# A change to a kernel

A Trainium2 kernel in raw Bass. Each change is traced through the code before it is run; then its result is given, and at the end why.

## The inputs

From the reference program:

~~~python
kernel_name = 'mk_flamingo_gated_d1_seqx_r2_c07e27'
~~~

The reference program's inputs, by name, type and shape:

~~~text
x: float32 [32, 100, 512]
ctx_1024: float32 [32, 722, 512]
g_xattn: float32 [1]
g_ffn: float32 [1]
L0_xattn_wq: float32 [512, 512]
L0_xattn_bq: float32 [512]
L0_xattn_wk: float32 [512, 512]
L0_xattn_bk: float32 [512]
L0_xattn_wv: float32 [512, 512]
L0_xattn_bv: float32 [512]
L0_xattn_wo: float32 [512, 512]
L0_xattn_bo: float32 [512]
L0_ffn_g_info: float32 [12, 2, 512]
L0_ffn_W_qkv: float32 [512, 1536]
L0_ffn_W_proj: float32 [512, 512]
L0_ffn_b_proj: float32 [512]
~~~

## The kernel

This version passes the check below. Parts that the changes do not touch are left out, as marked.

~~~python
from contextlib import ExitStack
import numpy as np
import concourse.bass as bass
from concourse import mybir
F32 = mybir.dt.float32
F32R = mybir.dt.float32r
ALU = mybir.AluOpType
ACT = mybir.ActivationFunctionType
AX = mybir.AxisListType
P = 128
B, S, D = 32, 100, 512
C = 722
H, HD = 16, 32
KT = D // P
HPT = P // HD
REG = 5
ROWS = B * S
# ... lines 18 to 32 left out
    def sb(self, name, shape, dt=F32):
        return self.ctx.enter_context(self.nc.sbuf_tensor(self.prefix + name, shape, dt))
# ... lines 35 to 46 left out
def three_products(pe, out, left_hi, left_lo, right_hi, right_lo, first, last):
    pe.matmul(out, left_hi, right_hi, start=first, stop=False)
    pe.matmul(out, left_hi, right_lo, start=False, stop=False)
    return pe.matmul(out, left_lo, right_hi, start=False, stop=last)
# ... lines 51 to 62 left out
class CrossWeights:
    def __init__(self, nc, ctx):
        m = Memory(nc, ctx, "w_")
        self.hi = [m.sb(f"{name}_hi", [P, KT, D], F32R) for name in ("wk", "wv")]
        self.lo = [m.sb(f"{name}_lo", [P, KT, D], F32R) for name in ("wk", "wv")]
# ... lines 68 to 73 left out
GROUPS = B // GB
# ... lines 75 to 77 left out
def stage_queries(nc, shared, cross_w, x, wq, bq, ident_dram, q_parts, context, wk, wv, bk, neg_ident_dram):
    with ExitStack() as ctx:
# ... lines 80 to 82 left out
        w_hi, w_lo = m.sb("w_hi", [P, KT, D], F32R), m.sb("w_lo", [P, KT, D], F32R)
# ... lines 84 to 97 left out
        turned, product = bank[:4], bank[4:]
        wq_in, bias_in, w_split = m.sem("wq_in"), m.sem("bias_in"), m.sem("w_split")
# ... lines 100 to 113 left out
        def _(sp):
# ... lines 115 to 129 left out
            def store(g):
                sp.wait_ge(q_hi_ready, g * KT + KT)
                sp.wait_ge(q_lo_ready, g * KT + KT)
                for part, tile in enumerate((q_hi[g % 2], q_lo[g % 2])):
                    dst = q_parts[part].rearrange("(k p) n -> p k n", p=P)
                    sp.dma_start(dst[:, :, g * GS:(g + 1) * GS], f32(tile[:])).then_inc(stored[g % 2], 16)
# ... lines 136 to 146 left out
            for g in range(GROUPS - 1):
                if g + ROW_BUFS < GROUPS:
                    load(g + ROW_BUFS)
                store(g)
# ... lines 151 to 154 left out
        def _(pool):
            for n in range(2):
# ... lines 157 to 159 left out
                pool.tensor_tensor(cross_w.lo[n][:], cross_raw[n][:], cross_w.hi[n][:], ALU.subtract
                                   ).then_inc(cross_w.lo_done, 1)
            pool.wait_ge(cross_w.lo_done, 2)
            for k in range(KT):
                pool.wait_ge(cross_w.ct_hi_done, k + 1)
                pool.tensor_tensor(cross_w.ct_lo[:, k, :], shared.columns[:, k, :], cross_w.ct_hi[:, k, :],
                                   ALU.subtract).then_inc(cross_w.ct_lo_done, 1)
        @block.vector
        def _(dve):
            dve.memset(eps[:], EPS).then_inc(eps_set, 1)
            STEPS = GB + GB
            def statistics(g):
                at = g % 2
# ... lines 173 to 175 left out
                for r in range(GB):
                    if g == 0:
                        dve.wait_ge(first_in[r], 16)
                    step.done(dve.bn_stats(stats[at][:, r, :], rows[g % ROW_BUFS][:, r, :]))
                step.wait(dve)
                dve.sem_inc(stats_seen, 1)
                for r in range(GB):
                    step.done(dve.bn_aggr(moments[at][:, r, :], stats[at][:, r, :]))
            def normalise(g):
                at = g % 2
                dve.wait_ge(act_std, g + 1)
                dve.reciprocal(rstd[at][:], std[at][:]).then_inc(rstd_ready, 1)
# ... lines 188 to 190 left out
                for r in range(GB):
                    last = dve.tensor_scalar(normed[at][:, r, :], rows[g % ROW_BUFS][:, r, :], moments[at][:, r, 0:1],
                                             rstd[at][:, r:r + 1], ALU.subtract, ALU.mult)
                last.then_inc(normed_ready, 1)
            def split_rows(g):
                for k in range(KT):
                    dve.wait_ge(xt_hi_ready, g * KT + k + 1)
                    dve.tensor_tensor(xt_lo[g % 2][:, k, :], turned[k][:, 0:GS], xt_hi[g % 2][:, k, :],
                                      ALU.subtract).then_inc(xt_lo_ready, 1)
            def split_queries(g):
                for k in range(KT):
                    dve.wait_ge(q_hi_ready, g * KT + k + 1)
                    dve.scalar_tensor_tensor(q_lo[g % 2][:, k, :], product[k][:, 0:GS], bias[:, k:k + 1],
                                             q_hi[g % 2][:, k, :], ALU.add, ALU.subtract).then_inc(q_lo_ready, 1)
            statistics(0)
            normalise(0)
            dve.wait_ge(w_split, 1)
            dve.tensor_tensor(w_lo[:], w_raw[:], w_hi[:], ALU.subtract).then_inc(w_split, 1)
# ... lines 209 to 224 left out
        def _(act):
# ... lines 226 to 233 left out
            def split_rows(g):
                for k in range(KT):
                    act.wait_ge(turned_ready, g * KT + k + 1)
                    act.activation(xt_hi[g % 2][:, k, :], turned[k][:, 0:GS], ACT.Copy).then_inc(xt_hi_ready, 1)
# ... lines 238 to 244 left out
            def split_cross(n):
                act.wait_ge(cross_in[n], 16)
                act.activation(cross_w.hi[n][:], cross_raw[n][:], ACT.Copy).then_inc(cross_w.hi_done, 1)
# ... lines 248 to 254 left out
            act.activation(w_hi[:], w_raw[:], ACT.Copy).then_inc(w_split, 1)
# ... lines 256 to 272 left out
        def _(pe):
            pe.wait_ge(shared.ident_in, 16)
            def turn(g):
                pe.wait_ge(normed_ready, g + 1)
                for k in range(KT):
                    for r in range(GB):
                        last = pe.transpose(turned[k][:, r * S:(r + 1) * S],
                                            normed[g % 2][:, r, k * P:(k + 1) * P], ident[0:S, 0:S])
                    last.then_inc(turned_ready, 1)
            def project(g):
                pe.wait_ge(xt_lo_ready, g * KT + KT)
                for n in range(KT):
                    if g:
                        pe.wait_ge(q_lo_ready, (g - 1) * KT + n + 1)
                    for k in range(KT):
                        cols = slice(n * P, (n + 1) * P)
                        last = three_products(pe, product[n][:, 0:GS], w_hi[:, k, cols], w_lo[:, k, cols],
                                              xt_hi[g % 2][:, k, :], xt_lo[g % 2][:, k, :], k == 0, k == KT - 1)
                    last.then_inc(product_ready, 1)
            turn(0)
            pe.wait_ge(w_split, 2)
            project(0)
            pe.wait_ge(xt_lo_ready, KT)
            turn(1)
            for g in range(1, GROUPS):
# ... lines 298 to 300 left out
                project(g)
# ... lines 302 to 308 left out
VW = 2 * HD + 2
HG = 2
PR = 3
V_PARTS, K_PARTS = 4, 2
V_HELD = 4
PARTS = {"values": V_PARTS, "keys": K_PARTS}
def front_plan():
    plan, peaks = [], 0
    parts = [(t, p) for t in range(CT) for p in range(V_PARTS)]
    spread = len(parts) - V_HELD
    for n, (t, p) in enumerate(parts[:spread]):
        plan.append(("values", t, p))
        if p == V_PARTS - 1 and t < KT:
            plan.append(("split", t, 0))
        while peaks < H and peaks * spread < n * H:
            plan.append(("peak", peaks, 0))
            peaks += 1
            if peaks % HPT == 2 and peaks > HPT:
                plan.append(("shift", peaks // HPT - 1, 0))
    plan += [("peak", n, 0) for n in range(peaks, H)]
    held = [("values", t, p) for t, p in parts[spread:]]
    return plan + held[:2] + [("scores", 0, 0)] + held[2:] + [("shift", KT - 1, 0)]
KEY_WORK = [("keys", n, p) for n in range(2 * KT) for p in range(K_PARTS)]
WORK_AFTER = (1, 1, 1, 1, 1, 1, 0, 1, 1, 1, 0, 1, 1, 1, 1, 1, 1, 1)
def batch_plan(with_next):
    plan = [piece for piece in front_plan() if with_next or piece[0] != "split"]
# ... lines 335 to 345 stand in the diff
def work_use(kind, index, b):
    if kind == "values":
        return index, A_FIRST + b * A_USES + index
    return (index, index) if b is None else (CT + index, A_FIRST + b * A_USES + CT + index)
def stage_cross(nc, shared, cross_w, context, q_parts, mix_parts, prob_sums, wo):
    with ExitStack() as ctx:
        m = Memory(nc, ctx, "c_")
        ident, columns, columns_in = shared.ident, shared.columns, shared.columns_in
        (wk_hi, wv_hi), (wk_lo, wv_lo) = cross_w.hi, cross_w.lo
        neg_ident, key_bias = cross_w.neg_ident, cross_w.key_bias
        ct_hi = [cross_w.ct_hi, m.sb("ct_hi1", [P, KT, C], F32R)]
        ct_lo = [cross_w.ct_lo, m.sb("ct_lo1", [P, KT, C], F32R)]
        k_hi = [m.sb(f"k_hi{i}", [P, C], F32R) for i in range(2)]
        k_lo = [m.sb(f"k_lo{i}", [P, C], F32R) for i in range(2)]
        k_stack = m.sb("k_stack", [SROWS, H, C], F32R)
        q_stack = m.sb("q_stack", [SROWS, H, S], F32R)
        v = m.sb("v", [P, CT, H, VW], F32R)
        peak = m.sb("peak", [S, H])
        prob = [m.sb(f"prob{i}", [P, CT, S]) for i in range(2)]
        parted = [m.sb(f"parted{i}", [P, CT, 2, S], F32R) for i in range(PR)]
        mixed = m.sb("mixed", [VW, H, S])
        work = [m.ps(f"work{i}", [P, 512]) for i in range(2)]
        pair = [m.ps(f"pair{i}", [P, 2, 512]) for i in range(2)]
        mix = [m.ps(f"mix{i}", [P, 512]) for i in range(2)]
        shift_bank = mix[0][:, HG * 2 * S:HG * 2 * S + S]
        consts_in = cross_w.consts_in
        cleared, padded = m.sem("cleared"), m.sem("padded")
        ct_hi_done, ct_lo_done = cross_w.ct_hi_done, cross_w.ct_lo_done
        q_in = [m.sem(f"q_in{half}") for half in range(2)]
# ... lines 375 to 378 left out
        scores_full, exp_hi_done, exp_done = m.sem("scores_full"), m.sem("exp_hi_done"), m.sem("exp_done")
# ... lines 380 to 382 left out
        def all_batches(engine, body):
            for b in range(B):
                body(b, b % 2, b < B - 1, b == 0)
        def c_rows(t):
            return P if t < CT - 1 else C_LAST
        def stack_queries(engine, b, half):
            heads = slice(half * H // 2, (half + 1) * H // 2)
            for n, part in enumerate((0, 0, 1)):
                src = q_parts[part].rearrange("(h d) n -> d h n", d=HD)[:, heads, bass.ds(b * S, S)]
                engine.dma_start(f32(q_stack[n * HD:(n + 1) * HD, heads, :]), src).then_inc(q_in[half], 16)
        @block.sync
        def _(sp):
# ... lines 395 to 399 left out
            def store_mix(b):
                sp.wait_ge(mixed_done, (b + 1) * (H // HG))
                for n in range(2):
                    dst = mix_parts[n].rearrange("(h d) n -> d h n", d=HD)[:, :, bass.ds(b * S, S)]
                    sp.dma_start(dst, mixed[n * HD:(n + 1) * HD, :, :]).then_inc(stored, 16)
                sp.dma_start(prob_sums.rearrange("(a h) n -> a h n", a=1)[:, :, bass.ds(b * S, S)],
                             mixed[2 * HD:2 * HD + 1, :, :]).then_inc(stored, 16)
            for half in range(2):
                stack_queries(sp, 0, half)
# ... lines 409 to 422 left out
            with sp.Fori(0, B - 2) as b:
                body(b)
            sp.wait_ge(ct_lo_done, B * KT)
            shared.load_wo(sp, wo)
            body(B - 2, False)
            store_mix(B - 1)
            sp.wait_ge(stored, 48 * B)
        @block.gpsimd
        def _(pool):
            def split_columns(b, odd):
                for k in range(KT):
                    pool.wait_ge(ct_hi_done, b * KT + k + 1)
                    pool.tensor_tensor(ct_lo[odd][:, k, :], columns[:, k, :], ct_hi[odd][:, k, :], ALU.subtract
# ... lines 436 to 443 left out
            with pool.Fori(0, B // 2 - 1) as u:
                split_columns(u * 2 + 1, 1)
                split_columns(u * 2 + 2, 0)
            split_columns(B - 1, 1)
        @block.scalar
        def _(act):
            act.wait_ge(consts_in, 32)
            def emit(kind, i, part, b, odd, with_next=False):
# ... lines 452 to 457 left out
                elif kind in ("values", "keys"):
# ... lines 459 to 465 left out
                    else:
                        n, half = divmod(i, 2)
                        if half == 0 and not (b is None and n < 2):
                            before = (n + 2) % KT
                            times = 0 if b is None else b + 1
                            act.wait_ge(k_in[before], (times + (1 if n >= 2 else 0)) * 16 * 3 * HPT)
                        cols = HALVES[half]
# ... lines 473 to 475 left out
                elif kind == "scores":
# ... lines 477 to 484 left out
                    act.activation(prob[i % 2][:, :, :].rearrange("p (a t) s -> p a t s", a=2), logits,
                                   ACT.Exp).then_inc(exp_done, 1)
# ... lines 487 to 491 left out
            def body(b, odd, with_next, first=False):
# ... lines 493 to 496 left out
        def _(dve):
# ... lines 498 to 500 left out
            def emit(kind, i, part, b, stored_before=True):
                if part < PARTS.get(kind, 1) - 1:
                    return
                if kind in ("values", "keys"):
# ... lines 505 to 507 left out
                    if kind == "values":
                        r = c_rows(i)
                        ins = dve.tensor_tensor(v[0:r, i, :, HD:2 * HD],
                                                bank[0:r, :].rearrange("p (h d) -> p h d", d=HD),
                                                v[0:r, i, :, 0:HD], ALU.subtract)
                    else:
                        n, half = divmod(i, 2)
                        cols = HALVES[half]
                        ins = dve.scalar_tensor_tensor(k_lo[n % 2][:, cols], bank[:, 0:cols.stop - cols.start],
                                                       key_bias[:, n:n + 1], k_hi[n % 2][:, cols],
                                                       ALU.add, ALU.subtract)
# ... lines 519 to 529 left out
                elif kind == "scores":
                    dve.wait_ge(exp_done, b * H + i + 1)
# ... lines 532 to 534 left out
                    dve.tensor_tensor(p[:, :, 1, :], prob[i % 2][:], p[:, :, 0, :], ALU.subtract
                                      ).then_inc(p_lo_done, 1)
                elif kind == "mix" and i % HG == HG - 1:
# ... lines 538 to 541 left out
                    dve.tensor_reduce(mixed[:, g * HG:(g + 1) * HG, :],
                                      mix[g % 2][0:VW, 0:HG * 2 * S].rearrange("p (h a s) -> p h s a", a=2, s=S),
# ... lines 544 to 547 left out
            def body(b, odd, with_next, first=False):
                for kind, i, part in batch_plan(with_next):
                    emit(kind, i, part, b, not first)
            all_batches(dve, body)
        @block.tensor
        def _(pe):
            def emit(kind, i, part, b, odd):
                if kind in ("values", "keys"):
                    local, use = work_use(kind, i, b)
                    bank = work[local % 2]
                    if part == 0 and not (b is None and local < 2):
                        pe.wait_ge(work_lo, use - 1)
                        pe.wait_ge(work_hi, use - 1)
                    if kind == "keys":
                        n, half = divmod(i, 2)
                        cols = HALVES[half]
                        of_next = 1 - odd
                        if i == 0:
                            after = 0 if b is None else b + 1
                            pe.wait_ge(ct_lo_done, after * KT + (part + 1) * KT // K_PARTS)
                        for k in range(part * KT // K_PARTS, (part + 1) * KT // K_PARTS):
                            wcols = slice(n * P, (n + 1) * P)
                            last = three_products(pe, bank[:, 0:cols.stop - cols.start], wk_hi[:, k, wcols],
                                                  wk_lo[:, k, wcols], ct_hi[of_next][:, k, cols], ct_lo[of_next][:, k, cols],
                                                  k == 0, k == KT - 1)
                    else:
                        r = c_rows(i)
                        cols = slice(i * P, i * P + r)
                        for k in range(part * KT // V_PARTS, (part + 1) * KT // V_PARTS):
                            last = three_products(pe, bank[0:r, :], ct_hi[odd][:, k, cols], ct_lo[odd][:, k, cols],
# ... lines 578 to 597 left out
                elif kind == "scores":
# ... lines 599 to 602 left out
                    else:
                        pe.wait_ge(exp_done, b * H + i - 1)
# ... lines 605 to 610 left out
                elif kind == "mix":
                    g, at = divmod(i, HG)
# ... lines 613 to 615 left out
                    if at == 0 and g >= 2:
                        pe.wait_ge(mixed_done, b * (H // HG) + g - 1)
                    pe.wait_ge(p_lo_done, b * H + i + 1)
                    for t in range(CT):
                        r = c_rows(t)
                        last = pe.matmul(mix[g % 2][0:VW, at * 2 * S:(at + 1) * 2 * S], v[0:r, t, i, :],
# ... lines 622 to 629 left out
            def body(b, odd, with_next, first=False):
# ... lines 631 to 633 left out
TILES = ROWS // P
# ... lines 635 to 638 left out
def stage_rows(nc, shared, x, mix_parts, prob_sums, inverses, bv, g_xattn, bo, g_info, w_qkv, g_ffn, b_proj, x1_dram,
               qk_parts, values_dram, sim_dram):
    with ExitStack() as ctx:
# ... lines 642 to 644 left out
        w_hi = [m.sb(f"w_hi{i}", [P, KT, D], F32R) for i in range(4)]
# ... lines 646 to 668 left out
        turned_x, mixed = m.ps("turned_x", [P, KT, P]), m.ps("mixed", [P, D])
# ... lines 670 to 691 left out
        def _(sp):
# ... lines 693 to 758 left out
            with sp.Fori(1, TILES - 3) as t:
                body(t)
            body(TILES - 3, more_parts=False)
            store_x1(TILES - 1)
            store_qk(TILES - 3)
            store_values(TILES - 2)
            store_qk(TILES - 2)
            store_values(TILES - 1)
            store_qk(TILES - 1)
            sp.wait_ge(x1_stored, 16 * TILES)
            sp.wait_ge(qk_stored, 64 * TILES)
            sp.wait_ge(v_stored, 16 * TILES)
            sp.wait_ge(sim_stored, 16 * TILES)
        @block.gpsimd
        def _(pool):
# ... lines 774 to 795 left out
            with pool.Fori(1, TILES - 2) as t:
                add_ffn_bias(t)
                join_attn(t + 2, True)
            for t in (TILES - 2, TILES - 1):
                add_ffn_bias(t)
        @block.scalar
        def _(act):
            def split_weights(n):
                act.wait_ge(w_in[n - 1] if n else shared.wo_in, 16)
                act.activation(w_hi[n][:], raw[n], ACT.Copy).then_inc(w_hi_done, 1)
# ... lines 806 to 864 left out
            for t in range(2, TILES - 2):
                body(t)
            body(TILES - 2, more_attn=False)
            split_normed(TILES - 1)
            split_qk(TILES - 2)
            queries(TILES - 1, True)
            query_root(TILES - 1)
            keys(TILES - 1)
            values(TILES - 1, True)
            split_qk(TILES - 1)
        @block.vector
        def _(dve):
            dve.wait_ge(sums_in, 16)
            dve.reciprocal(sums[:], sums[:]).then_inc(sums_done, 1)
            def split_weights(n):
                dve.wait_ge(w_hi_done, n + 1)
                dve.tensor_tensor(w_lo[n][:], raw[n], w_hi[n][:], ALU.subtract).then_inc(w_lo_done, 1)
# ... lines 882 to 898 left out
            def split_attn(t):
                dve.wait_ge(a_hi, t + 1)
                dve.tensor_tensor(at_lo[:], attn[:], at_hi[:], ALU.subtract).then_inc(a_lo, 1)
            def residual(t, stored_before):
# ... lines 903 to 907 left out
                step.done(dve.scalar_tensor_tensor(x1[:], mixed[:], gate[:], x_rows[:], ALU.mult, ALU.add))
# ... lines 909 to 920 left out
                dve.tensor_scalar(normed[:], x1[:], moments[:, 0:1], rstd[:], ALU.subtract, ALU.mult
                                  ).then_inc(normed_ready, 1)
            def split_normed(t):
                dve.wait_ge(n_hi, t + 1)
                dve.tensor_tensor(nt_lo[:], turned_x[:], nt_hi[:], ALU.subtract).then_inc(n_lo, 1)
# ... lines 926 to 945 left out
            def split_qk(t, stored_before=True):
                if stored_before:
                    dve.wait_ge(qk_stored, 64 * t)
                for n, scale in enumerate((-LOGIT_SCALE, 1.0)):
                    dve.wait_ge(qk_hi_done, 2 * t + n + 1)
                    dve.scalar_tensor_tensor(qk_lo[n][:], turned_qk[n][:], scale, qk_hi[n][:], ALU.mult,
                                             ALU.subtract).then_inc(qk_lo_done, 1)
# ... lines 953 to 967 left out
            for t in range(2, TILES - 2):
                body(t)
            body(TILES - 2, more_attn=False)
            split_normed(TILES - 1)
            split_qk(TILES - 2)
            similarity(TILES - 1, query_sums(TILES - 1), True)
            split_qk(TILES - 1)
        @block.tensor
        def _(pe):
            pe.wait_ge(consts_in, 96)
            def mix_attn(t):
                pe.wait_ge(a_lo, t + 1)
                for k in range(KT):
                    last = three_products(pe, mixed[:], at_hi[:, k, :], at_lo[:, k, :], w_hi[0][:, k, :],
# ... lines 982 to 988 left out
            def project(n):
                for k in range(KT):
                    last = three_products(pe, product[n][:], nt_hi[:, k, :], nt_lo[:, k, :], w_hi[n + 1][:, k, :],
                                          w_lo[n + 1][:, k, :], k == 0, k == KT - 1)
                last.then_inc(q_full if n == 0 else kv_full, 1)
            def project_all(t, follows):
# ... lines 995 to 997 left out
                project(0)
                if follows:
                    pe.wait_ge(kv_out, 2 * t)
                project(1)
                project(2)
# ... lines 1003 to 1005 left out
                if follows:
                    pe.wait_ge(qk_lo_done, 2 * t)
                for n in range(2):
                    for k in range(KT):
                        last = pe.transpose(turned_qk[n][:, k, :], qkv[:, n, k * P:(k + 1) * P], ident[:])
                    last.then_inc(qk_turned, 1)
            def body(t, before=2):
                turn_normed(t)
                if before:
                    turn_qk(t - 1, before > 1)
                mix_attn(t + 1)
                project_all(t, before > 0)
            pe.wait_ge(w_lo_done, 1)
            mix_attn(0)
            pe.wait_ge(w_lo_done, 4)
            body(0, 0)
            body(1, 1)
            for t in range(2, TILES - 1):
                body(t)
            turn_normed(TILES - 1)
            turn_qk(TILES - 2)
            project_all(TILES - 1, True)
            turn_qk(TILES - 1)
SIDE = REG + 1
QR = S + SIDE
PAIRS = B // 2
STACKS = 3
# ... lines 1033 to 1038 stand in the diff
def stage_self(nc, shared, qk_parts, values_dram, sim_dram, x1_dram, table_dram, g_ffn, w_proj, fold_dram, out):
    with ExitStack() as ctx:
        m = Memory(nc, ctx, "s_")
        ident = shared.ident
        fold = m.sb("fold", [QR, 2, S])
        raw = m.sb("raw", [P, KT, D])
        w_hi, w_lo = m.sb("w_hi", [P, KT, D], F32R), m.sb("w_lo", [P, KT, D], F32R)
        gate = m.sb("gate", [P, 1])
        sim = m.sb("sim", [B, S])
        ends, ends_all = m.sb("ends", [B, 2]), m.sb("ends_all", [B, 2])
        low_high = m.sb("low_high", [1, 2])
        ones = m.sb("ones", [1, B])
        spread = m.sb("spread", [B, 2])
        classes = m.sb("classes", [B, 2, S + 2 * SIDE])
        tables = m.sb("tables", [B, 2, TW], F32R)
        q_stack = [m.sb(f"q_stack{i}", [SCORE_ROWS, H, 2 * QR], F32R) for i in range(STACKS)]
        k_stack = [m.sb(f"k_stack{i}", [SCORE_ROWS, H, 2 * S], F32R) for i in range(STACKS)]
        unit_column = m.sb("unit_column", [STACK, 1])
        values = [m.sb(f"values{i}", [S, D]) for i in range(DEEP)]
        x1 = [m.sb(f"x1{i}", [P, D]) for i in range(DEEP)]
        prob = m.sb("prob", [QR, HPT, KT, S])
        shift, inv = m.sb("shift", [QR, H]), m.sb("inv", [QR, H])
        total = [m.sb(f"total{i}", [QR, H]) for i in range(2)]
        pt = m.sb("pt", [S, H, QR])
        mixed = m.sb("mixed", [QR, D])
        ot_hi = [m.sb(f"ot_hi{i}", [P, KT, P], F32R) for i in range(2)]
        ot_lo = [m.sb(f"ot_lo{i}", [P, KT, P], F32R) for i in range(2)]
        y = [m.sb(f"y{i}", [P, D]) for i in range(2)]
        scores = m.ps("scores", [P, HPT, 512])
        turned = [m.ps(f"turned{i}", [P, 512]) for i in range(2)]
        mix_bank, proj_bank = m.ps("mix_bank", [P, 512]), m.ps("proj_bank", [P, 512])
        consts_in, w_in = m.sem("consts_in"), m.sem("w_in")
        w_split, gate_ready = m.sem("w_split"), m.sem("gate_ready")
        sim_in, ends_step, ends_turned = m.sem("sim_in"), m.sem("ends_step"), m.sem("ends_turned")
        tables_ready, tables_stored = m.sem("tables_ready"), m.sem("tables_stored")
        pair_in, copies_done = [m.sem(f"pair_in{i}") for i in range(STACKS)], m.sem("copies_done")
        v_in, x1_in = [m.sem(f"v_in{i}") for i in range(DEEP)], [m.sem(f"x1_in{i}") for i in range(DEEP)]
        scored, shift_done, exp_done, inv_done = m.sem("scored"), m.sem("shift_done"), m.sem("exp_done"), m.sem("inv_done")
        p_turned, pt_act, pt_dve = m.sem("p_turned"), m.sem("pt_act"), m.sem("pt_dve")
        mix_full, mixed_done = m.sem("mix_full"), m.sem("mixed_done")
        o_turned, ot_hi_done, ot_lo_done = m.sem("o_turned"), m.sem("ot_hi_done"), m.sem("ot_lo_done")
        proj_full, y_ready = m.sem("proj_full"), m.sem("y_ready")
        stored = [m.sem(f"stored{i}") for i in range(2)]
        cleared = m.sem("cleared")
# ... lines 1083 to 1090 stand in the diff
            def load_pair(first, buf):
                load_stacks(first, buf)
                load_tables(first, buf)
            def load_stacks(first, buf):
                for stack, at, places in ((q_stack, SIDE, ((0, 0, 2), (2, 0, 1))), (k_stack, 0, ((0, 2, 1), (1, 2, 2)))):
                    for place, part, parts in places:
                        src = qk_parts[part:part + parts].rearrange("a (d h) n -> (a d) h n", h=H)
                        sp.dma_start(f32(stack[buf][place * HD:(place + parts) * HD, :, at:at + 2 * S]),
                                     src[:, :, first * S:(first + 2) * S]).then_inc(pair_in[buf], 16)
            def load_tables(first, buf):
                for odd in range(2):
                    of_batch = table_dram[first + odd:first + odd + 1].rearrange("a r n -> r a n")
                    at = QUERIES_AT + odd * SIDE
                    sp.dma_start(f32(k_stack[buf][STACK:SCORE_ROWS, :, odd * S:(odd + 1) * S]),
                                 repeated(of_batch[:, :, 0:S], 1, H)).then_inc(pair_in[buf], 16)
                    sp.dma_start(f32(q_stack[buf][STACK:SCORE_ROWS, :, odd * QR:(odd + 1) * QR]),
                                 repeated(of_batch[:, :, at:at + QR], 1, H)).then_inc(pair_in[buf], 16)
            def load_values(b):
                sp.dma_start(values[b % DEEP][:], values_dram[b * S:(b + 1) * S, :]).then_inc(v_in[b % DEEP], 16)
            def load_x1(t):
                sp.dma_start(x1[t % DEEP][:], x1_dram[t * P:(t + 1) * P, :]).then_inc(x1_in[t % DEEP], 16)
            sp.dma_start(gate[:], row_of(g_ffn, P)).then_inc(consts_in, 16)
            load_stacks(0, 0)
            sp.wait_ge(tables_ready, 1)
            sp.dma_start(table_dram, f32(tables[:])).then_inc(tables_stored, 16)
            sp.dma_start(fold[:], fold_dram.rearrange("e q s -> q e s")).then_inc(consts_in, 16)
            load_values(0)
            sp.wait_ge(tables_stored, 16)
            load_tables(0, 0)
            sp.dma_start(raw[:], w_proj.rearrange("(k p) n -> p k n", p=P)).then_inc(w_in, 16)
            load_x1(0)
            for n in range(1, DEEP):
                load_values(n)
                load_x1(n)
            for n in range(1, STACKS):
                load_pair(2 * n, n)
# ... lines 1127 to 1145 stand in the diff
        def _(pool):
            unit = repeated(repeated(unit_column[:].unsqueeze(2), 1, H), 2, REG)
            gaps = [(buf, at) for buf in range(STACKS) for at in (REG, 2 * QR - 1)]
            for n, (buf, at) in enumerate(gaps):
                if n:
                    pool.wait_ge(cleared, n)
                pool.memset(f32(q_stack[buf][0:STACK, :, at:at + 1]), 0.0).then_inc(cleared, 1)
            pool.wait_ge(cleared, 2 * STACKS)
            pool.memset(unit_column[:], 1.0).then_inc(cleared, 1)
            pool.wait_ge(cleared, 2 * STACKS + 1)
            for pair in range(PAIRS):
                buf = pair % STACKS
                pool.wait_ge(pair_in[buf], (pair // STACKS + 1) * 16 * A_PAIR_LOADS)
                for to, at in ((0, SIDE), (2 * QR - SIDE, SIDE + S)):
                    rows = q_stack[buf][0:STACK, :, at:at + REG]
                    pool.tensor_tensor(q_stack[buf][0:STACK, :, to:to + REG], rows, unit, ALU.mult
                                       ).then_inc(copies_done, 1)
        @block.scalar
        def _(act):
            def exponentials(b, j):
                if j == 0 and b >= 2:
                    act.wait_ge(inv_done, b - 1)
                act.wait_ge(shift_done, b * HPT + j + 1)
                for k in range(KT):
                    at = j * KT + k
                    last = act.activation(prob[:, j, k, :], scores[0:QR, j, k * S:(k + 1) * S], ACT.Exp,
                                          bias=shift[:, at:at + 1], scale=-1.0, accum_out=total[b % 2][:, at:at + 1])
                last.then_inc(exp_done, 1)
            def turn_back(b, n):
                act.wait_ge(p_turned, b * HPT + n + 1)
                act.activation(pt[:, n * HPT:(n + 1) * HPT, :],
                               turned[0][0:S, 0:HPT * QR].rearrange("p (j q) -> p j q", j=HPT), ACT.Copy
# ... lines 1178 to 1182 left out
            for b in range(B):
                last = b == B - 1
# ... lines 1185 to 1191 left out
                if b == 0:
                    act.wait_ge(w_in, 16)
                    act.activation(w_hi[:], raw[:], ACT.Copy).then_inc(w_split, 1)
        @block.vector
        def _(dve):
# ... lines 1197 to 1202 left out
            step.done(dve.tensor_reduce(low_high[:, 0:1], mix_bank[0:1, 0:B], AX.X, ALU.min))
            step.done(dve.tensor_reduce(low_high[:, 1:2], mix_bank[0:1, B:2 * B], AX.X, ALU.max))
            dve.wait_ge(ends_turned, 2)
            step.done(dve.tensor_copy(ends_all[:], proj_bank[0:B, 0:2]))
            step.wait(dve)
            step.done(dve.tensor_tensor(spread[:, 0:1], ends_all[:, 1:2], ends_all[:, 0:1], ALU.subtract))
# ... lines 1209 to 1212 left out
            step.done(dve.tensor_scalar(sim[:], sim[:], ends_all[:, 0:1], spread[:, 1:2], ALU.subtract, ALU.mult))
# ... lines 1214 to 1217 left out
            step.wait(dve)
            step.done(dve.tensor_scalar(classes[:, 1, :], classes[:, 0, :], -1.0, 1.0, ALU.mult, ALU.add))
            step.wait(dve)
            step.done(dve.tensor_copy(tables[:, :, QUERIES_AT:TW], classes[:]))
            step.done(dve.tensor_scalar(tables[:, 0, 0:S], classes[:, 1, SIDE:SIDE + S], MASKED, None, ALU.mult))
            step.done(dve.tensor_scalar(tables[:, 1, 0:S], classes[:, 0, SIDE:SIDE + S], MASKED, None, ALU.mult))
            step.wait(dve)
            dve.memset(f32(tables[:, :, 0:REG]), 0.0).then_inc(tables_ready, 1)
            def shift_of(b, j):
                dve.wait_ge(scored, b * HPT + j + 1)
                dve.tensor_reduce(shift[:, j * KT:(j + 1) * KT],
                                  scores[0:QR, j, 0:KT * S].rearrange("p (k s) -> p k s", k=KT), AX.X, ALU.min
                                  ).then_inc(shift_done, 1)
            def invert(b):
                dve.wait_ge(exp_done, b * HPT + HPT)
                dve.reciprocal(inv[:], total[b % 2][:]).then_inc(inv_done, 1)
            def turn_back(b, n):
                dve.wait_ge(p_turned, b * HPT + n + 1)
                dve.tensor_copy(pt[:, n * HPT:(n + 1) * HPT, :],
                                turned[n % 2][0:S, 0:HPT * QR].rearrange("p (j q) -> p j q", j=HPT)
                                ).then_inc(pt_dve, 1)
            def weigh(b):
                dve.wait_ge(mix_full, b + 1)
                dve.wait_ge(inv_done, b + 1)
                dve.tensor_tensor(mixed[:].rearrange("p (m a d) -> p m a d", a=HPT, d=HD),
                                  mix_bank[0:QR, :].rearrange("p (m a d) -> p m a d", a=HPT, d=HD),
# ... lines 1244 to 1250 stand in the diff
                dve.wait_ge(o_turned, b + 1)
                for t, lo, hi in pieces:
                    if t >= 2:
                        dve.wait_ge(proj_full, t - 1)
                    last = dve.tensor_copy(ot_hi[t % 2][:, :, lo - t * P:hi - t * P], folded[:, :, lo - b * S:hi - b * S])
                last.then_inc(ot_hi_done, 1)
                dve.wait_ge(ot_hi_done, b + 1)
                for t, lo, hi in pieces:
                    at = slice(lo - t * P, hi - t * P)
                    last = dve.tensor_tensor(ot_lo[t % 2][:, :, at], folded[:, :, lo - b * S:hi - b * S],
                                             ot_hi[t % 2][:, :, at], ALU.subtract)
                last.then_inc(ot_lo_done, 1)
            def result(t):
                dve.wait_ge(proj_full, t + 1)
                dve.wait_ge(x1_in[t % DEEP], 16 * (t // DEEP) + 16)
                if t == 0:
                    dve.wait_ge(gate_ready, 1)
                if t >= 2:
                    dve.wait_ge(stored[t % 2], 16 * (t // 2))
                dve.scalar_tensor_tensor(y[t % 2][:], proj_bank[:], gate[:], x1[t % DEEP][:], ALU.mult, ALU.add
                                         ).then_inc(y_ready, 1)
            for j in range(HPT):
                shift_of(0, j)
            for b in range(B):
                last = b == B - 1
                turn_back(b, 0)
                if not last:
                    shift_of(b + 1, 0)
                turn_back(b, 1)
                if not last:
                    shift_of(b + 1, 1)
                if b:
                    split_mix(b - 1)
                invert(b)
                if not last:
                    shift_of(b + 1, 2)
# ... lines 1287 to 1300 stand in the diff
            pe.transpose(mix_bank[0:1, 0:B], ends[:, 0:1], ident[0:B, 0:B])
            pe.transpose(mix_bank[0:1, B:2 * B], ends[:, 1:2], ident[0:B, 0:B]).then_inc(ends_turned, 1)
            pe.wait_ge(ends_step, 5)
            pe.matmul(proj_bank[0:B, 0:2], ones[:], low_high[:], start=True, stop=True).then_inc(ends_turned, 1)
            pe.wait_ge(ends_step, 6)
            pe.wait_ge(consts_in, 32)
            pe.wait_ge(cleared, 2 * STACKS)
            def score(b, j):
                pair, odd = divmod(b, 2)
                buf = pair % STACKS
# ... lines 1311 to 1316 stand in the diff
                                     k_stack[buf][:, h, odd * S:(odd + 1) * S], start=True, stop=True)
                last.then_inc(scored, 1)
            def turn_probs(b, n):
                pe.wait_ge(exp_done, b * HPT + n + 1)
                for k in range(KT):
                    last = pe.transpose(turned[n % 2][0:S, k * QR:(k + 1) * QR], prob[:, n, k, :],
                                        ident[0:QR, 0:QR])
                last.then_inc(p_turned, 1)
            def mix(b, n):
                for k in range(KT):
                    cols = slice((k * HPT + n) * HD, (k * HPT + n + 1) * HD)
                    last = pe.matmul(mix_bank[0:QR, cols], pt[:, n * KT + k, :], values[b % DEEP][:, cols],
                                     start=True, stop=True)
                if n == HPT - 1:
                    last.then_inc(mix_full, 1)
            def fold_mix(b):
# ... lines 1333 to 1358 stand in the diff
                if not last:
                    score(b + 1, 0)
                if b:
                    pe.wait_ge(pt_dve, 3 * b)
# ... lines 1363 to 1380 stand in the diff
                if not last:
# ... lines 1382 to 1394 stand in the diff
    mix_parts = nc.dram_tensor("mix_parts", [2, D, ROWS], F32).ap()
    prob_sums = nc.dram_tensor("prob_sums", [H, ROWS], F32).ap()
    inverses = nc.dram_tensor("inverses", [H, ROWS], F32).ap()
    x1 = nc.dram_tensor("x1", [ROWS, D], F32).ap()
    qk_parts = nc.dram_tensor("qk_parts", [4, D, ROWS], F32).ap()
    values = nc.dram_tensor("values", [ROWS, D], F32).ap()
    sim = nc.dram_tensor("sim", [ROWS, 1], F32).ap()
    tables = nc.dram_tensor("tables", [B, 2, TW], F32).ap()
    x_rows = x.rearrange("b s d -> (b s) d")
    with ExitStack() as ctx:
        shared = Shared(nc, ctx)
        with ExitStack() as early:
            cross_w = CrossWeights(nc, early)
            stage_queries(nc, shared, cross_w, x, wq, bq, ident, q_parts, ctx_1024, wk, wv, bk, neg_ident)
            stage_cross(nc, shared, cross_w, ctx_1024, q_parts, mix_parts, prob_sums, wo)
        stage_rows(nc, shared, x_rows, mix_parts, prob_sums, inverses, bv, g_xattn, bo, g_info, w_qkv, g_ffn, b_proj, x1,
                   qk_parts, values, sim)
        stage_self(nc, shared, qk_parts, values, sim, x1, tables, g_ffn, w_proj, fold,
                   out.rearrange("b s d -> (b s) d"))
INPUTS = ["x", "ctx_1024", "g_xattn", "g_ffn", "L0_xattn_wq", "L0_xattn_bq", "L0_xattn_wk", "L0_xattn_bk",
          "L0_xattn_wv", "L0_xattn_bv", "L0_xattn_wo", "L0_xattn_bo", "L0_ffn_g_info", "L0_ffn_W_qkv",
          "L0_ffn_W_proj", "L0_ffn_b_proj"]
def kernel(**inputs):
    import concourse.bacc as bacc
    from concourse.bass_utils import run_bass_kernel_spmd
    fold = np.zeros((2, QR, S), np.float32)
    for odd in range(2):
        rows, copies = (0, S) if odd else (SIDE, 0)
        for q in range(S):
            fold[odd, rows + q, q] = 0.5 if q < REG else 1.0
        for q in range(REG):
            fold[odd, copies + q, q] = 0.5
    arrays = {name: np.ascontiguousarray(inputs[name]) for name in INPUTS}
    arrays["ctx_1024"] = np.ascontiguousarray(arrays["ctx_1024"].transpose(0, 2, 1))
    arrays |= {"ident": np.eye(P, dtype=np.float32), "neg_ident": -np.eye(HPT, dtype=np.float32),
               "fold": fold}
# ... lines 1431 to 1433 left out
    out = nc.dram_tensor("out", (B, S, D), F32, kind="ExternalOutput").ap()
    flamingo_block(nc, *args, out)
    result = run_bass_kernel_spmd(nc, [{f"in_{name}": a for name, a in arrays.items()}], core_ids=[0])
    return result.results[0]["out"]
~~~

## The check

Each version is built for the chip and then run in the instruction-level simulator with its race detector on. The run must end, and the outputs must be finite and agree with the reference within bounds. A version can fail by a data race, a semaphore race, a deadlock, NaN or inf, wrong values, a read of memory that it has not written, or a refusal by the build. The simulator fills memory that was never written with NaN and refuses most reads of bytes that still belong to an earlier tile.

## Change 1, to the kernel above

~~~diff
--- before.py
+++ after.py
@@ -335,11 +335,11 @@
     for h in range(H + 2):
         if 0 < h < H:
             plan.append(("scores", h, 0))
+        if h >= 2:
+            plan.append(("mix", h - 2, 0))
         if with_next:
             at = sum(WORK_AFTER[:h])
             plan += KEY_WORK[at:at + WORK_AFTER[h]]
-        if h >= 2:
-            plan.append(("mix", h - 2, 0))
     return plan
 A_USES = CT + 2 * KT
 A_FIRST = 2 * KT
@@ -1033,6 +1033,7 @@
 RING = 2 * STACKS
 DEEP = 3
 SCORE_ROWS = STACK + 2
+HURRY = 25
 QUERIES_AT = S
 TW = QUERIES_AT + S + 2 * SIDE
 A_PAIR_LOADS = 8
@@ -1083,8 +1084,12 @@
         block = ctx.enter_context(nc.Block())
         def tiles_within(b):
             return b * S // P
-        def tile_of(b):
-            return tiles_within(b + 1) - 1 if tiles_within(b + 1) > tiles_within(b) else None
+        def units_by(b):
+            if b == B + 1:
+                return KT * TILES
+            return min(KT * tiles_within(max(b - 1, 0)), max(0, 3 * (b - 2) + max(0, b - HURRY)))
+        def tiles_ending(b):
+            return range(units_by(b) // KT, units_by(b + 1) // KT)
         @block.sync
         def _(sp):
             sp.dma_start(sim[:], sim_dram.rearrange("(b s) a -> b (s a)", s=S)).then_inc(sim_in, 16)
@@ -1127,19 +1132,22 @@
             def store(t):
                 sp.wait_ge(y_ready, t + 1)
                 sp.dma_start(out[t * P:(t + 1) * P, :], y[t % 2][:]).then_inc(stored[t % 2], 16)
-            for b in range(B):
-                done = tile_of(b - 1) if b else None
-                if done is not None:
+            def store_ending(b):
+                for done in tiles_ending(b):
                     store(done)
                     if done + DEEP < TILES:
                         load_x1(done + DEEP)
+            for b in range(B):
+                if b:
+                    store_ending(b - 1)
                 if b + DEEP < B:
                     sp.wait_ge(mix_full, b + 1)
                     load_values(b + DEEP)
                 if b % 2 == 0 and b + RING < B:
                     sp.wait_ge(scored, (b + 2) * HPT)
                     load_pair(b + RING, b // 2 % STACKS)
-            store(TILES - 1)
+            store_ending(B - 1)
+            store_ending(B)
             for odd in range(2):
                 sp.wait_ge(stored[odd], 16 * ((TILES + 1 - odd) // 2))
         @block.gpsimd
@@ -1244,7 +1252,7 @@
                                   repeated(inv[:].rearrange("p (a m) -> p m a", m=KT).unsqueeze(3), 3, HD),
                                   ALU.mult).then_inc(mixed_done, 1)
             def split_mix(b):
-                folded = proj_bank[:, 0:KT * S].rearrange("p (k s) -> p k s", k=KT)
+                folded = turned[0][:, 0:KT * S].rearrange("p (k s) -> p k s", k=KT)
                 edges = [b * S, tiles_within(b + 1) * P, (b + 1) * S]
                 pieces = [(lo // P, lo, hi) for lo, hi in ((max(edges[0], 0), max(edges[0], edges[1])),
                                                            (max(edges[0], edges[1]), edges[2])) if lo < hi]
@@ -1287,14 +1295,15 @@
                 turn_back(b, 3)
                 if not last:
                     shift_of(b + 1, 3)
-                if b and tile_of(b - 1) is not None:
-                    result(tile_of(b - 1))
+                for t in tiles_ending(b):
+                    result(t)
                 weigh(b)
                 if b == 0:
                     dve.wait_ge(w_split, 1)
                     dve.tensor_tensor(w_lo[:], raw[:], w_hi[:], ALU.subtract).then_inc(w_split, 1)
             split_mix(B - 1)
-            result(TILES - 1)
+            for t in tiles_ending(B):
+                result(t)
         @block.tensor
         def _(pe):
             pe.wait_ge(ends_step, 3)
@@ -1311,6 +1320,8 @@
                 if not odd and j == 0:
                     pe.wait_ge(pair_in[buf], (pair // STACKS + 1) * 16 * A_PAIR_LOADS)
                     pe.wait_ge(copies_done, 2 * pair + 2)
+                if b:
+                    pe.wait_ge(exp_done, (b - 1) * HPT + j + 1)
                 for k in range(KT):
                     h = k * HPT + j
                     last = pe.matmul(scores[0:QR, j, k * S:(k + 1) * S], q_stack[buf][:, h, odd * QR:(odd + 1) * QR],
@@ -1333,26 +1344,29 @@
                 pe.wait_ge(mixed_done, b + 1)
                 if b:
                     pe.wait_ge(ot_lo_done, b)
-                if tiles_within(b):
-                    pe.wait_ge(y_ready, tiles_within(b))
-                for k in range(KT):
-                    last = pe.matmul(proj_bank[:, k * S:(k + 1) * S], mixed[:, k * P:(k + 1) * P], fold[:, b % 2, :],
+                for k in range(KT):
+                    last = pe.matmul(turned[0][:, k * S:(k + 1) * S], mixed[:, k * P:(k + 1) * P], fold[:, b % 2, :],
                                      start=True, stop=True)
                 last.then_inc(o_turned, 1)
-            def project(b, half):
-                t = tile_of(b)
-                if half == 0:
-                    pe.wait_ge(ot_lo_done, b + 1)
-                for k in range(half * KT // 2, (half + 1) * KT // 2):
+            def project(first, last_unit):
+                for unit in range(first, last_unit):
+                    t, k = divmod(unit, KT)
+                    if k == 0:
+                        pe.wait_ge(ot_lo_done, -(-(t + 1) * P // S))
+                        if t:
+                            pe.wait_ge(y_ready, t)
+                        else:
+                            pe.wait_ge(w_split, 2)
                     last = three_products(pe, proj_bank[:], ot_hi[t % 2][:, k, :], ot_lo[t % 2][:, k, :], w_hi[:, k, :],
                                           w_lo[:, k, :], k == 0, k == KT - 1)
-                if half:
-                    last.then_inc(proj_full, 1)
+                    if k == KT - 1:
+                        last.then_inc(proj_full, 1)
             for j in range(HPT):
                 score(0, j)
             for b in range(B):
                 last = b == B - 1
-                done = tile_of(b - 1) if b else None
+                units = range(units_by(b), units_by(b + 1))
+                half = units.start + (len(units) + 1) // 2
                 if b:
                     pe.wait_ge(pt_act, b)
                 turn_probs(b, 0)
@@ -1363,18 +1377,17 @@
                 turn_probs(b, 1)
                 if not last:
                     score(b + 1, 1)
+                pe.wait_ge(pt_dve, 3 * b + 1)
                 if b:
                     fold_mix(b - 1)
-                pe.wait_ge(pt_dve, 3 * b + 1)
                 pe.wait_ge(v_in[b % DEEP], 16 * (b // DEEP) + 16)
                 mix(b, 0)
-                turn_probs(b, 2)
                 if not last:
                     score(b + 1, 2)
-                if done == 0:
-                    pe.wait_ge(w_split, 2)
-                if done is not None:
-                    project(b - 1, 0)
+                project(units.start, half)
+                if b:
+                    pe.wait_ge(ot_lo_done, b)
+                turn_probs(b, 2)
                 pe.wait_ge(pt_dve, 3 * b + 2)
                 mix(b, 1)
                 turn_probs(b, 3)
@@ -1382,13 +1395,11 @@
                     score(b + 1, 3)
                 pe.wait_ge(pt_act, b + 1)
                 mix(b, 2)
-                if done is not None:
-                    project(b - 1, 1)
+                project(half, units.stop)
                 pe.wait_ge(pt_dve, 3 * b + 3)
                 mix(b, 3)
             fold_mix(B - 1)
-            for half in range(2):
-                project(B - 1, half)
+            project(units_by(B), units_by(B + 1))
 def flamingo_block(nc, x, ctx_1024, g_xattn, g_ffn, wq, bq, wk, bk, wv, bv, wo, bo, g_info, w_qkv, w_proj, b_proj,
                    ident, neg_ident, fold, out):
     q_parts = nc.dram_tensor("q_parts", [2, D, ROWS], F32).ap()
~~~

### Trace

1. The hunks in order.
 - `batch_plan`: the `mix` piece moves ahead of the `keys` pieces (stage_cross; banks `work`, `mix`).
 - Constant `HURRY = 25`.
 - `tile_of` is replaced by `units_by` and `tiles_ending`.
 - SP: `store_ending` replaces the store by `tile_of`; touches `y_ready`, `stored`, `x1`.
 - DVE `split_mix`: `folded` now views `turned[0]` instead of `proj_bank`.
 - DVE loop: `result(t)` runs for `tiles_ending(b)`; the tail does so for B.
 - PE `score`: adds a wait on `exp_done`.
 - PE `fold_mix`: writes `turned[0]` and drops the `y_ready` wait.
 - PE `project`: goes by units, with waits on `ot_lo_done`, `y_ready`, `w_split` at k == 0.
 - PE loop: `fold_mix`, `turn_probs(b, 2)` and the projections move; the tail calls `project(units_by(B), units_by(B + 1))`.

2. `batch_plan`. PE and DVE read the same plan: DVE's `body` iterates `batch_plan(with_next)`. The `work` use number comes from `work_use(kind, index, b)`, which depends on the index only, and the order of keys among themselves stays. Question: can mix(h-2) before keys block? It waits `p_lo_done >= b*16 + i + 1`, made by DVE in its `scores` piece for head h-2, which stands earlier in every plan. PE's keys at slot h are not needed for it. No cycle is seen in the printed lines; ACT's handling of its plan is partly left out.

3. `units_by` by hand, with `tiles_within(b) = 100b // 128`.
 - b = 0, 1, 2: 0.
 - b = 3: min(4*1, 3) = 3.
 - b = 4: min(4*2, 6) = 6.
 - b = 5: min(12, 9) = 9.
 - b = 6: min(12, 12) = 12.
 - b = 16: min(44, 42) = 42.
 - b = 31: min(92, 93) = 92.
 - b = 32: min(96, 97) = 96.
 - b = 33: 100.
 The series never decreases and ends at KT * TILES = 100. `tiles_ending` then covers tiles 0 to 24 once each, so store and result counts agree: `stored[0]` gets 13 stores and `stored[1]` 12, matching the final waits.

4. `turned[0]` in place of `proj_bank`. The output is [128, 400] fp32, 1600 bytes, inside one 2 KiB bank. Who else uses that bank? `turn_probs(b, 0)` and `turn_probs(b, 2)`. DVE copies n = 0, 1 and 3, so `pt_dve` goes 3b+1, 3b+2, 3b+3; n = 2 belongs to ACT. PE waits `pt_dve >= 3b + 1` before `fold_mix(b - 1)`, so the n = 0 read is over. PE waits `ot_lo_done >= b` before `turn_probs(b, 2)`, so both DVE reads of `folded` are over. The last `fold_mix(31)` follows `pe.wait_ge(pt_act, b + 1)` with b = 31, that is 32. These uses are ordered.

5. `score`'s new wait: `score(b + 1, j)` waits `exp_done >= b*4 + j + 1`, the exponentials of (b, j). Those depend on `shift_of(b, j)`, issued on DVE one iteration earlier. `score(1, 0)` needs exp_done 1, which the first scores and `shift_of(0, 0)` give. No cycle there.

6. `project`, first trip. PE iteration 2 has units range(0, 3), half = 0 + 4//2 = 2. Unit 0 has t = 0, k = 0, and waits `ot_lo_done >= -(-1*128 // 100)` = 2 and `w_split >= 2`. `split_mix(1)` runs in DVE iteration 2, after `turn_back(2, 1)` and `shift_of(3, 1)`, whose PE sources `turn_probs(2, 1)` and `score(3, 1)` were issued before. Its own pieces reach tile 1 only, so no `proj_full` wait. `w_split` reaches 2 in DVE iteration 0. Iteration 2 goes through; unit 2 follows in the second half. `tiles_ending(2)` = range(0, 0), so `y_ready` stays 0.

7. PE iteration 3. Units are range(3, 6); len 3, half = 3 + (3 + 1)//2 = 5. `project(3, 5)` runs units 3 and 4. Unit 3 is t = 0, k = 3: it ends tile 0 and makes `proj_full` 1. Unit 4 is `divmod(4, 4)` = (1, 0). It waits `ot_lo_done >= -(-2*128 // 100)` = 3, then, as t is 1, `pe.wait_ge(y_ready, t)`, that is `y_ready >= 1`.
 - `ot_lo_done` 3: `split_mix(2)` covers rows 200 to 300, tiles 1 and 2; tile 2 waits `proj_full >= 1`, which unit 3 met. This part is satisfied.
 - `y_ready` 1: question, where is `result(0)` in DVE's order? `tiles_ending(3)` = range(3//4, 6//4) = range(0, 1), so it is in DVE iteration 3, below `turn_back(b, 3)` and `shift_of(b + 1, 3)`.

8. DVE iteration 3 against PE. DVE passes `turn_back(3, 0)`, `shift_of(4, 0)`, `turn_back(3, 1)`, `shift_of(4, 1)`, `split_mix(2)`, `invert(3)` and `shift_of(4, 2)`; PE issued `score(4, 2)` before `project`. Then `turn_back(3, 3)` waits `p_turned >= 3*4 + 3 + 1` = 16. PE has issued `turn_probs(3, 0)` and `turn_probs(3, 1)`, so `p_turned` is 14. `turn_probs(3, 2)` and `turn_probs(3, 3)` stand after `project(units.start, half)` in PE's stream, and PE is held on `y_ready`. The increment of `y_ready` printed is the one in `result`. DVE waits for PE's `turn_probs(3, 3)`, PE waits for DVE's `result(0)`. The Trainium skill (the architecture overview) gives each engine its own instruction stream with semaphores alone between them, so nothing carries either past its wait.

9. Could tile 0's result come earlier? `tiles_ending(2)` is empty and `result` itself needs `proj_full >= 1`, which unit 3 makes only in PE iteration 3. The printed DVE loop is complete between `split_mix(b - 1)` and `turn_back(b, 3)` and holds no `result`. The cycle stands on every schedule.

10. Remaining places. `load_x1(done + DEEP)` follows `store(done)`, which waits `y_ready >= done + 1`, so the x1 slot is free. The new `turned[0]` operands are PSUM for a PE write and DVE reads, both legal. `mix(b, 0)` follows `fold_mix(b - 1)`, which waits `mixed_done >= b`, so `mix_bank` has been read.

11. Weighing. The bank move and the storing order close. The unit split puts the first unit of tile 1 ahead of `turn_probs(3, 2)` and `turn_probs(3, 3)`, while its `y_ready` needs a DVE instruction behind the copy of `turn_probs(3, 3)`. That cycle is certain in batch 3 of stage_self, and nothing found in an earlier stage is met before it. The forecast is a deadlock.

Verdict before the run: it deadlocks (chance of passing: 4 in 100).

### Result

The version deadlocked.

~~~text
DeadlockException: Deadlock detected!
simulate(): machine quiescent with 37 timeline(s) still parked — deadlock:
  core 0 I-28980: parked on SemWait { wait: SyncWait { sync_type: semaphore, id: 225, ant_name: Some("s_mix_full"), wait_mode: sem_ge_imm, wait_value: Some(4), wait_reg: None }, receive_overhead_ns: 0 }
  core 0 I-29236: parked on SemWait { wait: SyncWait { sync_type: semaphore, id: 210, ant_name: Some("s_pair_in2"), wait_mode: sem_ge_imm, wait_value: Some(256), wait_reg: None }, receive_overhead_ns: 35 }
  core 0 I-29374: parked on SemWait { wait: SyncWait { sync_type: semaphore, id: 222, ant_name: Some("s_p_turned"), wait_mode: sem_ge_imm, wait_value: Some(15), wait_reg: None }, receive_overhead_ns: 8 }
[cut]
~~~

## Trying a fix

Steps 7 to 8 found it: `s_p_turned` 15 is ACT's `turn_back(3, 2)`, `s_mix_full` 4 SP's batch 3, `s_pair_in2` 256 Pool's pair 5; the message is cut. The same slip follows: `split_mix(8)` needs `proj_full` 6, `split_mix(17)` 13, both from units behind `ot_lo_done`.

~~~diff
--- before.py
+++ after.py
@@ -1034,5 +1034,5 @@
 DEEP = 3
 SCORE_ROWS = STACK + 2
-HURRY = 25
+HURRY = 18
 QUERIES_AT = S
 TW = QUERIES_AT + S + 2 * SIDE
@@ -1367,5 +1367,5 @@
                 last = b == B - 1
                 units = range(units_by(b), units_by(b + 1))
-                half = units.start + (len(units) + 1) // 2
+                half = min(units.stop, (units.start // KT + 1) * KT)
                 if b:
                     pe.wait_ge(pt_act, b)
~~~

The first part now ends at the first tile boundary, so a new tile starts there only if its predecessor's `result` ran in an earlier batch. With HURRY 18, `units_by(19)` is 52, so `split_mix(17)` gets `proj_full` 13; batch 9 reaches 24 units in time. The other batches recount well, with 25 tiles still stored. The risk is ACT's left-out order: `score(b + 1, 2)` now precedes `turn_probs(b, 2)`, which likely needs ACT's `turn_back(b, 2)` before the next exponentials. Chance of passing: 83 in 100.

The patched version passed the check.

The run confirms that `HURRY = 18` and the new `half` together end the deadlock, but tests neither line alone and does not isolate batches 9 and 18; the patched version was not run on a chip. It cures the fault. It gives up some of the spreading: the second part holds units only in batches 3, 4, 7, 8, 11, 12, 15 and 16, and from batch 18 on it is always empty. Issuing `result(t)` before `turn_back(b, 3)` would mend batch 3 too, but not batch 9.

## Why change 1 failed

The deciding rule is from the code and the architecture overview: separate in-order streams joined only by semaphores. Before the change, PE projected at most one whole tile per batch, so the next tile and the reuse of an `ot_hi` buffer came in a later batch, behind that tile's `result`. A chip would hang too.

The trace in hindsight. The forecast of a deadlock was right, and steps 7 and 8 decided it and hold. The result confirms that execution got as far as batch 3 of stage_self, so the doubt in step 2 about ACT's left-out plan caused no earlier stop. The trace walked `split_mix` against `proj_full` only for batches 2 and 3, so it did not reach the later cycles: by recount `split_mix` closes one on `proj_full` in batches 9, 13, 17 and 18, among others, and batch 7 repeats the `y_ready` cycle of batch 3. By recount the patched version has none of them. Step 2 is loose in one place: `work_use` goes by the kind and the batch as well as the index, though not by where `mix` stands in the plan. PE's wait for `y_ready` and DVE's for `p_turned` 16 are not in the printed part of the message.

To carry over. When work is cut into units that cross a tile boundary inside one loop trip, check that the engine freeing the single output bank issues that release before its next wait on work queued behind the new unit. Repeat this for each alignment of units and tiles, the buffer-reuse waits included.
